# A change to a kernel

A Trainium2 kernel in raw Bass. Each change is traced through the code before it is run; then its result is given, and at the end why.

## The inputs

From the reference program:

~~~python
kernel_name = 'mk_adaln_ffn_d2_seqx_r4_790d44'
~~~

The reference program's inputs, by name, type and shape:

~~~text
x: float32 [4, 512, 512]
fside_BxSxS_0: float32 [4, 512, 512]
cond_512: float32 [4, 128]
L0_cond_w: float32 [512]
L0_cond_u: float32 [512]
L0_ffn_router_scale: float32 [512]
L0_ffn_gate_w: float32 [512, 8]
L0_ffn_gate_up: float32 [8, 512, 1024]
L0_ffn_down: float32 [8, 512, 512]
L0_ffn_per_expert_scale: float32 [8]
L1_cond_w: float32 [512]
L1_cond_u: float32 [512]
L1_ffn_Wg: float32 [512, 8]
L1_ffn_w1: float32 [8, 512, 2048]
L1_ffn_w2: float32 [8, 2048, 512]
~~~

## The kernel

This version passes the check below. Parts that the changes do not touch are left out, as marked.

~~~python
from contextlib import ExitStack
import numpy as np
import concourse.bass as bass
from concourse import mybir
F32 = mybir.dt.float32
F32R = mybir.dt.float32r
BF16 = mybir.dt.bfloat16
I32 = mybir.dt.int32
U32 = mybir.dt.uint32
ALU = mybir.AluOpType
ACT = mybir.ActivationFunctionType
AX = mybir.AxisListType
P = 128
B, T, D = 4, 512, 512
S = B * T
NT = S // P
KD = D // P
TB = T // P
E = 8
NQ = B * KD
F0 = 512
F1 = 2048
CAP = 640
NG = 40
NTAB = NG + 4
ROWS = E * CAP
PADROWS = ROWS + CAP
HC = 256
NC1 = F1 // HC
W3, W4, WB = 3 * P, 4 * P, CAP - 3 * P
PART = ((0, W4), (W4, WB))
LIM = (W3, W4)
TXR = 80
NST = CAP // TXR
NGRP = E * F1 // P // 4
ZW = PADROWS // P * D // (NQ - KD)
NZ = NQ - KD + 2
E30 = float(np.exp(np.float64(30.0)))
CLIP = 30.0
assert NG * P == ROWS and 2 * S // P + E - 1 <= NG
ROUTE_A, ROUTE_B = NT // 2 + 2, NT // 2 + 5
ROUTE = ((0, 0, NT), (1, 0, NT // 2), (1, NT // 2, NT))
def static_wait(eng, sem, value):
    if isinstance(value, int) and value <= 0:
        return
    eng.wait_ge(sem, value)
def adaln_moe_kernel(nc, x, fs_t, params, rowpar, gu, dn, wc, out):
    ctx = ExitStack()
    with ctx:
        def sb(name, shape, dt):
            return ctx.enter_context(nc.sbuf_tensor(name, shape, dt))
        def sem(name):
            return ctx.enter_context(nc.semaphore(name))
        disp = nc.dram_tensor("disp", (PADROWS, D), F32, kind="Internal").ap()
        ybuf = [nc.dram_tensor(f"ybuf{l}", (ROWS + P, D), F32, kind="Internal").ap() for l in range(2)]
        ek_d = nc.dram_tensor("ek_d", (NQ, P, T), F32, kind="Internal").ap()
        eu_d = nc.dram_tensor("eu_d", (NQ, P, T), F32, kind="Internal").ap()
        ratio_d = nc.dram_tensor("ratio_d", (NQ, P, TB, P), F32, kind="Internal").ap()
# ... lines 59 to 97 left out
        cmp_m = sb("cmp_m", [P, E, NT], F32)
# ... lines 99 to 101 left out
        cmp_t = sb("cmp_t", [P, NTAB, E], F32)
        eidf = sb("eidf", [P, NTAB], F32)
        eidi = sb("eidi", [P, NTAB], I32)
        chgi = sb("chgi", [P, NTAB], I32)
# ... lines 106 to 117 left out
        def at(kb, name, shape, dt):
            nbytes = int(np.prod(shape[1:])) * (2 if dt == BF16 else 4)
            off = int(kb * 1024)
            assert arena0 + off + nbytes <= nc.sbuf_usable_end, (name, off + nbytes, nc.sbuf_usable_end - arena0)
            return nc.alloc_sbuf_tensor_at(name, shape, dt, offset=arena0 + off)
        h_rows = at(0, "h_rows", [P, NT, D], F32)
        x_rows = at(32, "x_rows", [P, NT, D], F32)
        zero = at(64, "zero", [P, ZW], F32)
        a_at = 72
        cA = {}
        for n, deep in (("kT", 2), ("e1", 2), ("e20", 2), ("e21", 2), ("ek", 2), ("ekv", 2), ("nb", 2), ("db", 2),
                        ("dv", 2), ("rat", 2), ("nf", 4), ("df", 4), ("dd", 4), ("r0", 4)):
            cA[n] = at(a_at, "A_" + n, [P, deep, T], F32)
            a_at += 2 * deep
        hT = at(a_at, "hT", [P, 2, KD, P], F32)
        sqj = at(a_at + 4, "sqj", [P, D], F32)
        wgh = [at(32 - 32 * i, f"wgh{i}", [P, KD, 2 * F0], F32R) for i in range(2)]
        wgl = [at(48 - 32 * i, f"wgl{i}", [P, KD, 2 * F0], F32R) for i in range(2)]
        wdh = [at(64 + 8 * i, f"wdh{i}", [P, KD, D], F32R) for i in range(2)]
        wdl = [at(80 + 8 * i, f"wdl{i}", [P, KD, D], F32R) for i in range(2)]
        xr = [at(96 + 2 * i, f"xr{i}", [P, D], F32) for i in range(2)]
        xth = [at(100 + 2 * i, f"xth{i}", [P, KD, P], F32R) for i in range(2)]
        xtl = [at(104 + 2 * i, f"xtl{i}", [P, KD, P], F32R) for i in range(2)]
        ga = at(108, "ga", [P, F0], F32)
        ath = [at(112 + 2 * i, f"ath{i}", [P, KD, P], F32R) for i in range(2)]
        atl = [at(116 + 2 * i, f"atl{i}", [P, KD, P], F32R) for i in range(2)]
        yb = [at(120 + 2 * i, f"yb{i}", [P, D], F32) for i in range(2)]
        rgu = [at(124 + 16 * i, f"rgu{i}", [P, KD, 2 * F0], F32) for i in range(2)]
        rdn = [at(156 + 8 * i, f"rdn{i}", [P, KD, D], F32) for i in range(2)]
# ... lines 147 to 165 left out
        def w1c(w, p):
            return w[p][:, 0:KD * HC].rearrange("p (k f) -> p k f", k=KD)
        def w2c(w, p):
            return w[p][:, KD * HC:].rearrange("p (s d) -> p s d", s=2)
        bank = [ctx.enter_context(nc.psum_tensor(f"bank{i}", [P, 512], F32)) for i in range(8)]
        TR = [bank[0], bank[1]]
        HTB = [bank[2], bank[3]]
        LGS, RK, TOT = [bank[4], bank[4], bank[7]], bank[5], bank[6]
        GP, UP, TX, TA, YD, TRD = bank[0], bank[1], bank[2], bank[3], bank[4], bank[5]
        HB, TXF = [bank[5], bank[6]], bank[7]
        TXS = [bank[7], bank[6]]
        def quad(bk):
            return bk[:, :].rearrange("p (k f) -> p k f", k=4)
# ... lines 179 to 214 left out
        d_gu, d_gelu, d_act = sem("D_gate_up_done"), sem("D_gelu"), sem("D_act")
        d_ta, d_ah, d_al = sem("D_act_turned"), sem("D_actT_hi"), sem("D_actT_lo")
        d_dn, d_ye = sem("D_down_done"), sem("D_y_copied")
# ... lines 218 to 233 left out
        f_h, f_hh, f_hl = sem("F_hidden"), sem("F_hidden_hi"), sem("F_hidden_lo")
# ... lines 235 to 239 left out
        def stage_ended(eng, s, of=5):
            eng.drain().then_inc(s, 1)
            eng.wait_ge(s, of)
        block = ctx.enter_context(nc.Block())
        @block.sync
        def _(sp):
            sp.dma_start(par[:, :], params).then_inc(s_par, 16)
            sp.dma_start(rowp[:, :], rowpar.partition_broadcast(P)).then_inc(s_par, 16)
            def load_k(b, ct):
                p, q = ct % 2, b * KD + ct
                static_wait(sp, s_dv, q - 1)
                static_wait(sp, s_e21, q - 1)
                sp.dma_start(cA["kT"][:, p, :], fs_t[q]).then_inc(s_kin[p], 16)
            def store_e(b, ct):
                p, q = ct % 2, b * KD + ct
                sp.wait_ge(s_ek, q + 1)
                sp.dma_start(ek_d[q], cA["ek"][:, p, :]).then_inc(s_eko[p], 16)
                sp.wait_ge(s_e21, q + 1)
                sp.dma_start(eu_d[q], cA["e21"][:, p, :]).then_inc(s_euo[p], 16)
            def load_x(b):
                sp.dma_start(x_rows[:, b * TB:(b + 1) * TB, :], x[b * TB:(b + 1) * TB].rearrange("j p d -> p j d"))\
                  .then_inc(s_x, 16)
# ... lines 262 to 275 left out
            def stage_a(b):
                for ct in range(KD):
                    load_k(b, ct)
                    store_e(b if ct >= 2 else b - 1, (ct + 2) % KD)
                    sp.dma_start(flat[:, bass.ds(((b - 1) * KD + ct) * ZW, ZW)], zero[:, 0:ZW]).then_inc(s_zout, 16)
# ... lines 281 to 289 left out
            def load_gu(t, p):
                e = sp.value_load(eidi[0:1, bass.ds(t, 1)], min_val=0, max_val=E - 1)
                c = sp.value_load(chgi[0:1, bass.ds(t, 1)], min_val=0, max_val=1)
                static_wait(sp, d_lgu, t - 1)
                sp.dma_start(rgu[p][:, :, :].rearrange("p k f -> p (k f)"),
                             gu[bass.ds(e, 1)].rearrange("o p f -> (o p) f"), cond=c,
                             bounds_check="skip_entire_dma").then_inc(d_rgu[p], 16)
            def load_dn(t, p):
                e = sp.value_load(eidi[0:1, bass.ds(t, 1)], min_val=0, max_val=E - 1)
                c = sp.value_load(chgi[0:1, bass.ds(t, 1)], min_val=0, max_val=1)
                static_wait(sp, d_ldn, t - 1)
                sp.dma_start(rdn[p][:, :, :].rearrange("p k f -> p (k f)"),
                             dn[bass.ds(e, 1)].rearrange("o p f -> (o p) f"), cond=c,
                             bounds_check="skip_entire_dma").then_inc(d_rdn[p], 16)
            def load_rows(t, p):
                static_wait(sp, d_tx, t - 1)
                sp.dma_start(xr[p][:, :], disp[bass.ds(t * P, P), :]).then_inc(d_xr[p], 16)
# ... lines 307 to 319 left out
            def stage_d(i, more_chunks):
                for p in range(2):
                    load_rows(2 * i + p + 3, 1 - p)
                    if p == 1 and more_chunks:
                        sp.wait_ge(c_num, i + 1)
                        sp.wait_ge(c_db, i + 1)
                        for n, src in (("kT", fs_t), ("ek", ek_d), ("e21", eu_d)):
                            sp.dma_start(cD[n][:, :], src[i + 1]).then_inc(c_in, 16)
                    load_gu(2 * i + p + 4, p)
                    load_dn(2 * i + p + 3, 1 - p)
# ... lines 330 to 333 left out
            for p in range(2):
                sp.wait_ge(d_rgu[p], 16 * (NG // 2 + 1))
                sp.wait_ge(d_rdn[p], 16 * (NG // 2 + 1 - p))
                sp.wait_ge(d_xr[p], 16 * (NG // 2 + 1 - p))
            stage_ended(sp, end_d)
            for j in range(NT):
# ... lines 340 to 349 left out
            def load_w(c, src, p):
                static_wait(sp, f_wl2, c - 1)
                sp.dma_start(wrw[p][:, :], wc[src]).then_inc(f_w[p], 16)
            def load_xg(st, p):
                static_wait(sp, f_tx, st - 1)
                sp.dma_start(xg[p][:, :], disp[bass.ds(st * TXR, TXR), :]).then_inc(f_xg[p], 16)
            load_w(0, 0, 0)
            load_xg(0, 0)
# ... lines 358 to 361 left out
            def stage_f(G, last):
                for p in range(2):
                    load_xg(NST + 2 * G + p, p)
                for p in range(2):
                    load_w(2 * G + 2 + p, 2 * G + p if last else 2 * G + 2 + p, p)
# ... lines 367 to 379 left out
        def _(pl):
# ... lines 381 to 386 left out
            g.memset(tick[:, :], 0.0).then_inc(s_const, 1)
            g.iota(vali[:, :], [[1, NTAB]], base=0, channel_multiplier=0).then_inc(s_const, 1)
            pl.wait_ge(s_const, 6)
            g.affine_select(out=ident[:, :], in_=ident[:, :], compare_op=ALU.not_equal, fill=1.0, base=0,
# ... lines 391 to 395 left out
            g.tensor_copy(iota_e[:, :], iota_t[:, 0:E]).then_inc(s_const, 1)
            g.tensor_scalar(iota_m[:, :], iota_t[:, 0:NT], float(P), None, ALU.mult).then_inc(s_const, 1)
            def carry_wait(c):
                g.tensor_tensor(tick[0:1, c:c + 1], tick[0:1, 0:1], tick[0:1, 0:1], ALU.add)
            def inverse_check(q, n):
                pl.wait_ge(s_r0, q + 1)
                g.tensor_tensor(cA["df"][:, n, :], cA["dd"][:, n, :], cA["r0"][:, n, :], ALU.mult).then_inc(s_t, 1)
# ... lines 403 to 425 left out
            def scatter(n):
                l, j0, j1 = ROUTE[n]
                pl.wait_ge(s_slot, n + 1)
                pl.wait_ge(s_zout, 16 * NZ)
                if l == 0:
                    stage_ended(pl, end_c[l])
                for k in range(2):
                    for j in range(j0, j1):
                        g.indirect_dma_start(disp[0:ROWS, :], bass.IndirectOffsetOnAxis(slot[l][:, k, j:j + 1], 0),
                                             h_rows[:, j, :], None, bounds_check=ROWS - 1, oob_is_err=False)\
                         .then_inc(s_sc[l], 16)
                if j1 == NT:
                    pl.wait_ge(s_sc[l], 16 * 2 * NT)
            scatter(0)
            def lo_dn(t, p):
                c = pl.value_load(chgi[0:1, bass.ds(t, 1)], min_val=0, max_val=1)
                pl.wait_ge(d_hdn, t + 1)
                static_wait(pl, d_ldn, t)
                carry_wait(7)
                with pl.If(c):
                    g.tensor_tensor(wdl[p][:, :, :], rdn[p][:, :, :], wdh[p][:, :, :].bitcast(F32), ALU.subtract)
                g.tensor_copy(tick[0:1, 8:9], tick[0:1, 0:1]).then_inc(d_ldn, 1)
            lo_dn(0, 0)
            def stage_d(i, cond):
                if cond:
                    pl.wait_ge(c_dd, i + 1)
                    g.tensor_tensor(cD["e21"][:, :], cD["dd"][:, :], cD["kT"][:, :], ALU.mult).then_inc(c_dv, 1)
                    pl.wait_ge(c_nb, i + 1)
                    g.tensor_tensor(cD["nf"][:, :], cD["nf"][:, :], cD["nb"][:, :], ALU.add).then_inc(c_s1, 1)
                lo_dn(2 * i + 1, 1)
                if cond:
                    pl.wait_ge(c_db, i + 1)
                    g.tensor_tensor(cD["df"][:, :], cD["df"][:, :], cD["db"][:, :], ALU.add).then_inc(c_s2, 1)
                    pl.wait_ge(c_s2, i + 1)
                    g.tensor_tensor(cD["dd"][:, :], cD["df"][:, :], cD["dd"][:, :], ALU.add).then_inc(c_den, 1)
                lo_dn(2 * i + 2, 0)
            with pl.Fori(0, NQ) as i:
# ... lines 463 to 466 left out
            def gather(l):
                for j in range(NT):
                    n = j % 4
                    for k, dst in ((0, y1g), (1, y2g)):
                        if l == 0 and j >= 4:
                            pl.wait_ge(e_p if k == 0 else e_x1, j - 3)
                        if l == 1 and j >= 4:
                            pl.wait_ge(g_o, 2 * (j - 4) + 1 + k)
                        g.indirect_dma_start(dst[n][:, :], None, ybuf[l][:, :],
                                             bass.IndirectOffsetOnAxis(slot[l][:, k, j:j + 1], 0),
                                             bounds_check=ROWS + P - 1, oob_is_err=False)\
                         .then_inc(e_g[k][n], 16)
# ... lines 479 to 482 left out
            def lo_w(part, wh_sem, wl_sem, c, p):
                pl.wait_ge(wh_sem, c + 1)
                g.tensor_tensor(part(wcl, p), part(wrw, p), part(wch, p).bitcast(F32), ALU.subtract)\
                 .then_inc(wl_sem, 1)
# ... lines 487 to 497 left out
        def _(act):
# ... lines 499 to 506 left out
            def route_tile(l, j, n):
                p = n % 2
                act.wait_ge(s_ht, NT * l + j + 1)
                s.activation(hT[:, p, :, :], quad(HTB[p]), ACT.Copy).then_inc(s_hte, 1)
                if l == 0:
                    static_wait(act, s_sq, j)
                    s.activation(sqj[:, :], h_rows[:, j, :], ACT.Square, accum_out=ssq[:, bass.ds(j, 1)])\
                     .then_inc(s_sq, 1)
            def exps(b, ct):
                p, q = ct % 2, b * KD + ct
                act.wait_ge(s_kin[p], 16 * (2 * b + ct // 2 + 1))
                static_wait(act, s_ekv, q - 1)
                s.activation(cA["e1"][:, p, :], cA["kT"][:, p, :], ACT.Exp).then_inc(s_e1, 1)
                static_wait(act, s_dd, q - 1)
                s.activation(cA["e20"][:, p, :], cA["kT"][:, p, :], ACT.Exp,
                             bias=u_col[0][:, ct:ct + 1]).then_inc(s_e20, 1)
                static_wait(act, s_euo[p], 16 * (2 * b + ct // 2))
                s.activation(cA["e21"][:, p, :], cA["kT"][:, p, :], ACT.Exp,
                             bias=u_col[1][:, ct:ct + 1]).then_inc(s_e21, 1)
            def first_inverse(q, n):
                act.wait_ge(s_dm, q + 1)
                s.activation(cA["r0"][:, n, :], cA["dd"][:, n, :], ACT.Ln).then_inc(s_ln, 1)
                act.wait_ge(s_ln, q + 1)
                s.activation(cA["r0"][:, n, :], cA["r0"][:, n, :], ACT.Exp, scale=-1.0).then_inc(s_r0, 1)
# ... lines 531 to 551 left out
            def softmax(n):
                l, j0, j1 = ROUTE[n]
                act.wait_ge(s_lx, n + 1)
                s.activation(ex[:, j0:j1, :], lgs[:, j0:j1, :], ACT.Exp).then_inc(s_ex, 1)
                if j1 == NT:
                    stage_ended(act, end_c[l])
            act.wait_ge(s_ms, 1)
            s.activation(rms[:, :], rstd[:, :], ACT.Sqrt).then_inc(s_rms, 1)
            softmax(0)
            def hi_gu(t, p, n_in):
                c = act.value_load(chgi[0:1, bass.ds(t, 1)], min_val=0, max_val=1)
                act.wait_ge(d_rgu[p], 16 * n_in)
                static_wait(act, d_gu, t - 1)
                static_wait(act, d_hgu, t)
                s.activation(tick[0:1, 1:2], tick[0:1, 0:1], ACT.Copy)
                with act.If(c):
                    s.activation(wgh[p][:, :, :], rgu[p][:, :, :], ACT.Copy)
                s.activation(tick[0:1, 2:3], tick[0:1, 0:1], ACT.Copy).then_inc(d_hgu, 1)
            def hi_dn(t, p, n_in):
                c = act.value_load(chgi[0:1, bass.ds(t, 1)], min_val=0, max_val=1)
                act.wait_ge(d_rdn[p], 16 * n_in)
                static_wait(act, d_dn, t - 1)
                static_wait(act, d_hdn, t)
                s.activation(tick[0:1, 3:4], tick[0:1, 0:1], ACT.Copy)
                with act.If(c):
                    s.activation(wdh[p][:, :, :], rdn[p][:, :, :], ACT.Copy)
                s.activation(tick[0:1, 4:5], tick[0:1, 0:1], ACT.Copy).then_inc(d_hdn, 1)
            def hi_x(t, p):
                act.wait_ge(d_tx, t + 1)
                s.activation(xth[p][:, :, :], quad(TX), ACT.Copy).then_inc(d_xh, 1)
            hi_gu(0, 0, 1)
            hi_dn(0, 0, 1)
            hi_x(0, 0)
            act.wait_ge(s_sc[0], 16 * 2 * NT)
            hi_gu(1, 1, 1)
            def store_y(t, p):
                act.wait_ge(d_dn, t + 1)
                s.activation(yb[p][:, :], YD[:, :], ACT.Copy).then_inc(d_ye, 1)
                act.wait_ge(d_ye, t + 1)
                act.dma_start(ybuf[0][bass.ds(t * P, P), :], yb[p][:, :]).then_inc(d_yo[p], 16)
            def stage_d(i, first, turn):
                for p in range(2):
                    t = 2 * i + p
                    hi_x(t + 1, 1 - p)
                    act.wait_ge(d_gu, t + 1)
                    s.activation(ga[:, :], GP[:, :], ACT.Gelu).then_inc(d_gelu, 1)
                    hi_gu(t + 2, p, i + 2)
                    if not (first and p == 0):
                        store_y(t - 1, 1 - p)
                    static_wait(act, d_yo[p], 16 * i)
                    act.wait_ge(d_ta, t + 1)
                    s.activation(ath[p][:, :, :], quad(TA), ACT.Copy).then_inc(d_ah, 1)
                    if p == 0 and turn:
                        act.wait_ge(c_tr, i - 1)
                        s.activation(rtb[:, :, :], quad(TRD), ACT.Copy).then_inc(c_rt, 1)
                        act.wait_ge(c_rt, i - 1)
                        act.dma_start(ratio_d[i - 2], rtb[:, :, :]).then_inc(c_out, 16)
                    hi_dn(t + 1, 1 - p, i + 1 + p)
                    if p == 1 and turn:
                        act.wait_ge(c_out, 16 * (i - 1))
# ... lines 612 to 618 left out
            for p in range(2):
                act.wait_ge(d_yo[p], 16 * NG // 2)
            stage_ended(act, end_d)
            for j in range(NT):
# ... lines 623 to 632 left out
            def hi_xg(st, par_next, cols, txb):
                act.wait_ge(f_tx, st + 1)
                s.activation(XTh[:, par_next, :, cols], txb[:, 0:4 * TXR].rearrange("p (k f) -> p k f", k=KD),
                             ACT.Copy).then_inc(f_xh, 1)
            def hi_w(part, wh_sem, c, p, n_in):
                act.wait_ge(f_w[p], 16 * n_in)
                s.activation(part(wch, p), part(wrw, p), ACT.Copy).then_inc(wh_sem, 1)
            def hi_h(f, p):
                act.wait_ge(f_h, f + 1)
                for h, (c, n) in enumerate(PART):
                    s.activation(hth[p][:, c:c + n], HB[h][:, 0:n], ACT.Relu).then_inc(f_hh, 1)
            hi_w(w1c, f_wh1, 0, 0, 1)
            for st in range(NST):
                hi_xg(st, 0, slice(st * TXR, (st + 1) * TXR), TXS[st % 2])
            hi_w(w2c, f_wh2, 0, 0, 1)
            hi_w(w1c, f_wh1, 1, 1, 1)
            hi_h(0, 0)
            def stage_f(e, g, ep, last):
                G = 4 * e + g
                for q in range(4):
# ... lines 653 to 663 left out
                if last:
                    act.wait_ge(f_y, 4 * G + 4)
                    for j in range(5):
                        if j == 0 and ep == 1:
                            act.wait_ge(f_yo, 80 * e)
                        s.activation(yo[j][:, :], bank[j][:, :], ACT.Copy).then_inc(f_ye, 1)
                    for j in range(5):
                        act.wait_ge(f_ye, 5 * e + j + 1)
                        act.dma_start(ybuf[1][bass.ds(e * CAP + j * P, P), :], yo[j][:, :]).then_inc(f_yo, 16)
            with act.Fori(0, E // 2) as e2:
                for ep in range(2):
# ... lines 675 to 681 left out
        def _(pe):
            m = nc.tensor
            def turn_rows(bank_, rows, np_=P, width=P):
                for k in range(KD):
                    last = m.transpose(bank_[:, k * width:(k + 1) * width], rows(k), ident[0:np_, 0:np_])
                return last
            def turn_h(l, j):
                static_wait(pe, s_hte, NT * l + j - 1)
                turn_rows(HTB[j % 2], lambda k: h_rows[:, j, k * P:(k + 1) * P]).then_inc(s_ht, 1)
            def logits(l, j):
                pe.wait_ge(s_hte, NT * l + j + 1)
                w = gate0s if l == 0 else gate[1]
                LG = LGS[0 if l == 0 else 1 if j < NT // 2 else 2]
                for k in range(KD):
                    last = m.matmul(LG[:, j * E:(j + 1) * E], hT[:, j % 2, k, :], w[:, k, :],
                                    start=(k == 0), stop=(k == KD - 1))
                last.then_inc(s_lg, 1)
# ... lines 699 to 725 left out
            stage_ended(pe, end_c[0])
            def turn_x(t, p, n_in):
                pe.wait_ge(d_xr[p], 16 * n_in)
                static_wait(pe, d_xl, t)
                turn_rows(TX, lambda k: xr[p][:, k * P:(k + 1) * P]).then_inc(d_tx, 1)
            def products(p, a_hi, a_lo, w_hi, w_lo, accs, width):
                for k in range(KD):
                    for n, (a, w) in enumerate(((a_hi, w_hi), (a_hi, w_lo), (a_lo, w_hi))):
                        for h, acc in enumerate(accs):
                            yield (acc[:, :], a[p][:, k, :], w[p][:, k, h * width:(h + 1) * width],
                                   k == 0 and n == 0, k == KD - 1 and n == 2)
            def if_rows(t, terms, n_last, done):
                terms = list(terms)
                with pe.If(t):
                    for o, a, w, start, stop in terms[:-n_last]:
                        m.matmul(o, a, w, start=start, stop=stop, skip_group_check=True)
                for o, a, w, start, stop in terms[-n_last:]:
                    last = m.matmul(o, a, w, start=start, stop=stop, skip_group_check=True)
                last.then_inc(done, 1)
            def hidden(t, p):
                some = pe.value_load(vali[0:1, bass.ds(t, 1)], min_val=0, max_val=1)
                pe.wait_ge(d_xl, t + 1)
                pe.wait_ge(d_lgu, t + 1)
                if_rows(some, products(p, xth, xtl, wgh, wgl, (GP, UP), F0), 2, d_gu)
            def turn_act(t):
                pe.wait_ge(d_act, t + 1)
                turn_rows(TA, lambda k: ga[:, k * P:(k + 1) * P]).then_inc(d_ta, 1)
            def down(t, p):
                some = pe.value_load(vali[0:1, bass.ds(t, 1)], min_val=0, max_val=1)
                pe.wait_ge(d_al, t + 1)
                pe.wait_ge(d_ldn, t + 1)
                static_wait(pe, d_ye, t)
                if_rows(some, products(p, ath, atl, wdh, wdl, (YD,), D), 1, d_dn)
            turn_x(0, 0, 1)
            def stage_d(i, first, turn):
                for p in range(2):
                    t = 2 * i + p
                    turn_x(t + 1, 1 - p, i + 1 + p)
                    hidden(t, p)
                    if not (first and p == 0):
                        down(t - 1, 1 - p)
                    turn_act(t)
                    if p == 0 and turn:
                        pe.wait_ge(c_rat, i - 1)
                        turn_rows(TRD, lambda j: cD["rat"][:, j * P:(j + 1) * P]).then_inc(c_tr, 1)
# ... lines 771 to 784 left out
                if j == ROUTE_B - 2:
                    ranks(1)
            ranks(2)
            stage_ended(pe, end_c[1])
            def turn_xg(st, p, n_in, txb, before):
                pe.wait_ge(f_xg[p], 16 * n_in)
                static_wait(pe, f_xl, before)
                turn_rows(txb, lambda k: xg[p][:, k * P:(k + 1) * P], TXR, TXR).then_inc(f_tx, 1)
            def hidden1(f, sub, wp, xp, four, five, not_four):
                static_wait(pe, f_hl, 2 * f)
                def part(h, c, n):
                    for k in range(KD):
                        for i, (w, a) in enumerate(((wch, XTh), (wch, XTl), (wcl, XTh))):
                            last = m.matmul(HB[h][:, 0:n], w1c(w, wp)[:, k, sub * P:(sub + 1) * P],
                                            a[:, xp, k, c:c + n], start=(k == 0 and i == 0),
                                            stop=(k == KD - 1 and i == 2), skip_group_check=True)
                    return last
                with pe.If(five):
                    part(1, W3, WB)
                with pe.If(four):
                    part(0, 0, W4).then_inc(f_h, 1)
                with pe.If(not_four):
                    part(0, 0, W3).then_inc(f_h, 1)
            def y_part(f, sub, wp, hp, zeroed, four, five, not_four):
                pe.wait_ge(f_hl, 2 * f + 2)
                if zeroed is not None:
                    pe.wait_ge(f_yz, zeroed)
                def rows(j, c):
                    for a, w in ((hth, wch), (hth, wcl), (htl, wch)):
                        last = m.matmul(bank[j][:, :], a[hp][:, c:c + P], w2c(w, wp)[:, sub, :],
                                        start=False, stop=False, skip_group_check=True)
                    return last
# ... lines 817 to 824 left out
            def row_counts(e):
                return [pe.value_load(more[0:1, n, bass.ds(e, 1)], min_val=0, max_val=1) for n in range(3)]
# ... lines 827 to 831 left out
            def stage_f(e, g, ep, last, now, after):
                G = 4 * e + g
# ... lines 834 to 860 left out
        def _(dve):
# ... lines 862 to 865 left out
            dve.wait_ge(s_aset, 1)
            v.tensor_scalar(half[:, :], tf[:, :], 0.5, 0.5, ALU.mult, ALU.add).then_inc(s_vset, 1)
            v.tensor_scalar(gsc[:, :], tf[:, :], -0.2, -0.8, ALU.mult, ALU.add).then_inc(s_vset, 1)
            dve.wait_ge(s_aset, 4)
            dve.wait_ge(s_vset, 3)
# ... lines 871 to 878 left out
            def scan(dst, src, d, reverse):
                st = slice(None, None, -1) if reverse else slice(None)
                return v.tensor_tensor_scan(dst[:, st], d.to_broadcast([P, T]), src[:, st], 0.0,
                                            ALU.mult, ALU.add)
            def scans(b, ct):
# ... lines 884 to 886 left out
                static_wait(dve, s_eko[p], 16 * (2 * b + ct // 2))
                v.tensor_scalar(cA["ek"][:, p, :], cA["e1"][:, p, :], E30, None, ALU.min).then_inc(s_ek, 1)
                v.scalar_tensor_tensor(cA["ekv"][:, p, :], cA["e1"][:, p, :], E30, cA["kT"][:, p, :],
                                       ALU.min, ALU.mult).then_inc(s_ekv, 1)
                dve.wait_ge(s_ek, q + 1)
                dve.wait_ge(s_e20, q + 1)
                v.scalar_tensor_tensor(cA["dd"][:, ct, :], cA["e20"][:, p, :], E30, cA["ek"][:, p, :],
                                       ALU.min, ALU.subtract).then_inc(s_dd, 1)
                dve.wait_ge(s_ekv, q + 1)
                scan(cA["nf"][:, ct, :], cA["ekv"][:, p, :], d, False).then_inc(s_nf, 1)
# ... lines 897 to 899 left out
            def num_den(q, ct):
                dve.wait_ge(s_s1, q + 1)
                v.tensor_tensor(cA["nf"][:, ct, :], cA["nf"][:, ct, :], cA["dv"][:, ct % 2, :], ALU.add)\
                 .then_inc(s_num, 1)
                dve.wait_ge(s_den, q + 1)
                v.tensor_scalar(cA["dd"][:, ct, :], cA["dd"][:, ct, :], 1e-8, None, ALU.max).then_inc(s_dm, 1)
            def ratio(q, ct):
                dve.wait_ge(s_r0, q + 1)
                dve.wait_ge(s_num, q + 1)
                v.tensor_tensor(cA["nf"][:, ct, :], cA["nf"][:, ct, :], cA["r0"][:, ct, :], ALU.mult).then_inc(s_a, 1)
                dve.wait_ge(s_a, q + 1)
                dve.wait_ge(s_t, q + 1)
                v.scalar_tensor_tensor(cA["rat"][:, ct % 2, :], cA["df"][:, ct, :], 2.0, cA["nf"][:, ct, :],
                                       ALU.subtract, ALU.mult).then_inc(s_rat, 1)
            def h_part(b, ct):
                q = b * KD + ct
                dve.wait_ge(s_tr, q + 1)
                rows = bass.ds(b * TB, TB)
                v.scalar_tensor_tensor(h_rows[:, rows, ct * P:(ct + 1) * P], x_rows[:, rows, ct * P:(ct + 1) * P],
                                       gsc[:, bass.ds(b, 1)], quad(TR[ct % 2]), ALU.mult, ALU.mult)\
                 .then_inc(s_h, 1)
# ... lines 921 to 944 left out
            def link(ins):
                steps[0] += 1
                ins.then_inc(s_vr, 1)
                dve.wait_ge(s_vr, steps[0])
            def over_e(a):
                return a.unsqueeze(2).to_broadcast([P, a.shape[1], E])
            def choose(n):
# ... lines 952 to 955 left out
                if l == 0:
                    dve.wait_ge(s_sq, NT)
                    v.tensor_scalar(rstd[:, :], ssq[:, :], 1.0 / D, 1e-6, ALU.mult, ALU.add).then_inc(s_ms, 1)
                    dve.wait_ge(s_rms, 1)
                    link(v.reciprocal(rstd[:, :], rms[:, :]))
# ... lines 961 to 963 left out
                link(v.tensor_reduce(mx[:, js], lgs[:, js, :], AX.X, ALU.max))
                v.tensor_tensor(lgs[:, js, :], lgs[:, js, :], over_e(mx[:, js]), ALU.subtract).then_inc(s_lx, 1)
                dve.wait_ge(s_ex, n + 1)
                link(v.tensor_reduce(sm[:, js], ex[:, js, :], AX.X, ALU.add))
# ... lines 968 to 979 left out
                link(last)
                v.tensor_tensor(msk[:, js, :], oh[:, 0, js, :], oh[:, 1, js, :], ALU.add).then_inc(s_mk, 1)
            def place(n):
                l, j0, j1 = ROUTE[n]
# ... lines 984 to 986 left out
                if l == 0:
                    link(v.tensor_copy(tot[:, :], TOT[:, 0:E]))
                    link(v.tensor_tensor(cmp_m[:, :, :], tot[:, :].unsqueeze(2).to_broadcast([P, E, NT]),
                                         iota_m[:, :].unsqueeze(1).to_broadcast([P, E, NT]), ALU.is_gt))
                    link(v.tensor_reduce(ntile[:, :], cmp_m[:, :, :], AX.X, ALU.add))
                    link(v.tensor_tensor_scan(ends[:, :], one8[:, :], ntile[:, :], 0.0, ALU.mult, ALU.add))
                    link(v.tensor_tensor(base[:, :], ends[:, :], ntile[:, :], ALU.subtract))
                    link(v.tensor_scalar(base[:, :], base[:, :], float(P), None, ALU.mult))
                    link(v.tensor_tensor(pos[:, :, :], rank, base[:, :].unsqueeze(1).to_broadcast([P, NT, E]), ALU.add))
                    link(v.tensor_tensor(cmp_t[:, :, :], ends[:, :].unsqueeze(1).to_broadcast([P, NTAB, E]),
                                         iota_t[:, :].unsqueeze(2).to_broadcast([P, NTAB, E]), ALU.is_le))
                    link(v.tensor_reduce(eidf[:, :], cmp_t[:, :, :], AX.X, ALU.add))
                    link(v.tensor_scalar(eidf[:, :], eidf[:, :], float(E - 1), None, ALU.min))
                    v.tensor_copy(eidi[:, :], eidf[:, :])
                    link(v.memset(chgi[:, :], 1))
                    v.tensor_tensor(chgi[:, 2:NG], eidf[:, 2:NG], eidf[:, 0:NG - 2], ALU.not_equal)
                    v.tensor_tensor(vali[:, :], iota_t[:, :], ends[:, E - 1:E].to_broadcast([P, NTAB]), ALU.is_lt)
                    link(v.memset(chgi[:, NG:NTAB], 0))
                else:
                    link(v.tensor_copy(pos[:, js, :], rank))
                if l == 1 and j1 == NT:
                    link(v.memset(moref[:, :, :], 0.0))
                    for n in range(2):
                        last = v.tensor_scalar(moref[:, n, 0:E], TOT[:, 0:E], float(LIM[n]), None, ALU.is_gt)
                    link(last)
# ... lines 1012 to 1042 left out
                        last = v.tensor_tensor(wtok[:, k, js], top[:, js, k], kept[:, k, js], ALU.mult)
                    link(last)
                v.tensor_copy(slot[l][:, :, js], slotf[:, :, js]).then_inc(s_slot, 1)
                if j1 == NT:
                    stage_ended(dve, end_c[l])
            choose(0)
            place(0)
            def lo_gu(t, p):
                c = dve.value_load(chgi[0:1, bass.ds(t, 1)], min_val=0, max_val=1)
                dve.wait_ge(d_hgu, t + 1)
                static_wait(dve, d_lgu, t)
                v.tensor_copy(tick[0:1, 5:6], tick[0:1, 0:1])
                with dve.If(c):
                    v.tensor_tensor(wgl[p][:, :, :], rgu[p][:, :, :], wgh[p][:, :, :].bitcast(F32), ALU.subtract)
                v.tensor_copy(tick[0:1, 6:7], tick[0:1, 0:1]).then_inc(d_lgu, 1)
            def lo_x(t, p):
                dve.wait_ge(d_xh, t + 1)
                v.tensor_tensor(xtl[p][:, :, :], quad(TX), xth[p][:, :, :].bitcast(F32), ALU.subtract)\
                 .then_inc(d_xl, 1)
            def terms(q):
                dve.wait_ge(c_in, 48 * (q + 1))
                v.tensor_tensor(cD["df"][:, :], cD["ek"][:, :], cD["kT"][:, :], ALU.mult).then_inc(c_ekv, 1)
                static_wait(dve, c_dm, q)
                v.scalar_tensor_tensor(cD["dd"][:, :], cD["e21"][:, :], E30, cD["ek"][:, :],
                                       ALU.min, ALU.subtract).then_inc(c_dd, 1)
            def scans_num(q):
                d = dec[:, 1, :, :].rearrange("p b c -> p (b c)")[:, bass.ds(q, 1)]
                static_wait(dve, c_num, q)
                dve.wait_ge(c_ekv, q + 1)
                scan(cD["nf"], cD["df"], d, False).then_inc(c_nf, 1)
                scan(cD["nb"], cD["df"], d, True).then_inc(c_nb, 1)
            def scans_den(q):
                d = dec[:, 1, :, :].rearrange("p b c -> p (b c)")[:, bass.ds(q, 1)]
                dve.wait_ge(c_nb, q + 1)
                scan(cD["df"], cD["ek"], d, False).then_inc(c_df, 1)
                scan(cD["db"], cD["ek"], d, True).then_inc(c_db, 1)
            def num(q):
                dve.wait_ge(c_s1, q + 1)
                static_wait(dve, c_rat, q)
                v.tensor_tensor(cD["num"][:, :], cD["nf"][:, :], cD["e21"][:, :], ALU.add).then_inc(c_num, 1)
            def bound(q):
                dve.wait_ge(c_den, q + 1)
                v.tensor_scalar(cD["inv"][:, :], cD["dd"][:, :], 1e-8, None, ALU.max).then_inc(c_dm, 1)
            def inverse(q):
                dve.wait_ge(c_dm, q + 1)
                v.reciprocal(cD["inv"][:, :], cD["inv"][:, :]).then_inc(c_inv, 1)
            def ratio1(q):
                dve.wait_ge(c_inv, q + 1)
                static_wait(dve, c_tr, q)
                v.scalar_tensor_tensor(cD["rat"][:, :], cD["num"][:, :], -1.0, cD["inv"][:, :],
                                       ALU.mult, ALU.mult).then_inc(c_rat, 1)
# ... lines 1094 to 1096 left out
            def stage_d(i, cond, fin):
                for p in range(2):
                    t = 2 * i + p
                    lo_x(t + 1, 1 - p)
                    dve.wait_ge(d_gelu, t + 1)
                    v.tensor_tensor(ga[:, :], ga[:, :], UP[:, :], ALU.mult).then_inc(d_act, 1)
                    if p == 0 and fin:
                        bound(i - 1)
                        inverse(i - 1)
                    if p == 1 and cond:
                        scans_num(i)
                        scans_den(i)
                    if p == 1 and fin:
                        ratio1(i - 1)
                    dve.wait_ge(d_ah, t + 1)
                    v.tensor_tensor(atl[p][:, :, :], quad(TA), ath[p][:, :, :].bitcast(F32), ALU.subtract)\
                     .then_inc(d_al, 1)
                    if p == 1 and cond:
                        num(i)
                    lo_gu(t + 2, p)
                    if p == 0 and cond:
                        terms(i)
# ... lines 1119 to 1125 left out
            def h1(j):
                dve.wait_ge(e_sg, j + 1)
                dve.wait_ge(e_r[j % 4], 16 * (j // 4 + 1))
                v.scalar_tensor_tensor(h_rows[:, j, :], sgx[j % 2][:, :], gsc[:, j // TB:j // TB + 1],
                                       rin[j % 4][:, :], ALU.mult, ALU.mult).then_inc(e_h, 1)
            for j in range(NT):
# ... lines 1132 to 1134 left out
                v.scalar_tensor_tensor(xpt[j % 2][:, :], y1g[n][:, :], wtok[:, 0, j:j + 1], xin[n][:, :],
                                       ALU.mult, ALU.add).then_inc(e_p, 1)
                dve.wait_ge(e_p, j + 1)
                dve.wait_ge(e_g[1][n], 16 * (j // 4 + 1))
                v.scalar_tensor_tensor(x_rows[:, j, :], y2g[n][:, :], wtok[:, 1, j:j + 1], xpt[j % 2][:, :],
                                       ALU.mult, ALU.add).then_inc(e_x1, 1)
                if j >= 1:
                    h1(j - 1)
# ... lines 1143 to 1149 left out
            def lo_xg(st, par_next, cols, txb):
                dve.wait_ge(f_xh, st + 1)
                v.tensor_tensor(XTl[:, par_next, :, cols], txb[:, 0:4 * TXR].rearrange("p (k f) -> p k f", k=KD),
                                XTh[:, par_next, :, cols].bitcast(F32), ALU.subtract).then_inc(f_xl, 1)
            def lo_h(f, p):
                for h, (c, n) in enumerate(PART):
                    dve.wait_ge(f_hh, 2 * f + h + 1)
                    v.scalar_tensor_tensor(htl[p][:, c:c + n], HB[h][:, 0:n], 0.0, hth[p][:, c:c + n].bitcast(F32),
                                           ALU.max, ALU.subtract).then_inc(f_hl, 1)
            for j in range(5):
                v.memset(bank[j][:, :], 0.0).then_inc(f_yz, 1)
# ... lines 1161 to 1163 left out
            def stage_f(e, g, ep, last):
                G = 4 * e + g
                for q in range(4):
                    if q % 2 == 0:
                        lo_xg(NST + 2 * G + q // 2, 1 - ep, bass.ds((2 * g + q // 2) * TXR, TXR), TXF)
                    lo_h(4 * G + q + 1, (q + 1) % 2)
                if last:
                    for j in range(5):
                        dve.wait_ge(f_ye, 5 * e + j + 1)
                        v.memset(bank[j][:, :], 0.0).then_inc(f_yz, 1)
# ... lines 1174 to 1180 left out
            for j in range(NT):
# ... lines 1182 to 1185 left out
                v.scalar_tensor_tensor(osb[n][:, :], y1g[n][:, :], wtok[:, 0, j:j + 1], x_rows[:, j, :],
                                       ALU.mult, ALU.add).then_inc(g_o, 1)
                dve.wait_ge(g_o, 2 * j + 1)
                dve.wait_ge(e_g[1][n], 16 * (NT // 4 + j // 4 + 1))
                v.scalar_tensor_tensor(osb[n][:, :], y2g[n][:, :], wtok[:, 1, j:j + 1], osb[n][:, :],
                                       ALU.mult, ALU.add).then_inc(g_o, 1)
def kernel(x, fside_BxSxS_0, cond_512, L0_cond_w, L0_cond_u, L0_ffn_router_scale, L0_ffn_gate_w,
           L0_ffn_gate_up, L0_ffn_down, L0_ffn_per_expert_scale, L1_cond_w, L1_cond_u, L1_ffn_Wg,
# ... lines 1194 to 1196 left out
    def cols(a):
        return np.asarray(a).reshape(KD, P).T
    def gates(a):
        return np.asarray(a).reshape(KD, P, E).transpose(1, 0, 2).reshape(P, KD * E)
    def blocks(a, k):
        a = np.asarray(a)
        return a.reshape(a.shape[0], k, P, a.shape[2]).transpose(0, 2, 1, 3).reshape(a.shape[0], P, -1)
# ... lines 1204 to 1217 left out
    args = [nc.dram_tensor(n, a.shape, mybir.dt.from_np(a.dtype), kind="ExternalInput").ap()
            for n, a in arrays.items()]
    out = nc.dram_tensor("out", (NT, P, D), F32, kind="ExternalOutput").ap()
# ... lines 1221 to 1224 left out
~~~

## The check

Each version is built for the chip and then run in the instruction-level simulator with its race detector on. The run must end, and the outputs must be finite and agree with the reference within bounds. A version can fail by a data race, a semaphore race, a deadlock, NaN or inf, wrong values, a read of memory that it has not written, or a refusal by the build. The simulator fills memory that was never written with NaN and refuses most reads of bytes that still belong to an earlier tile.

## Change 1, to the kernel above

~~~diff
--- before.py
+++ after.py
@@ -131,10 +131,11 @@
             a_at += 2 * deep
         hT = at(a_at, "hT", [P, 2, KD, P], F32)
         sqj = at(a_at + 4, "sqj", [P, D], F32)
-        wgh = [at(32 - 32 * i, f"wgh{i}", [P, KD, 2 * F0], F32R) for i in range(2)]
-        wgl = [at(48 - 32 * i, f"wgl{i}", [P, KD, 2 * F0], F32R) for i in range(2)]
-        wdh = [at(64 + 8 * i, f"wdh{i}", [P, KD, D], F32R) for i in range(2)]
-        wdl = [at(80 + 8 * i, f"wdl{i}", [P, KD, D], F32R) for i in range(2)]
+        wgu = at(0, "wgu", [P, 4, KD, 2 * F0], F32R)
+        wdn = at(64, "wdn", [P, 4, KD, D], F32R)
+        def place_of(w, n):
+            return w[:, bass.ds(n, 1), :, :].rearrange("p o k f -> p (o k) f")
+        wplace = cmp_m[:, :, :].rearrange("p e j -> p (e j)")[:, 0:NTAB].bitcast(I32)
         xr = [at(96 + 2 * i, f"xr{i}", [P, D], F32) for i in range(2)]
         xth = [at(100 + 2 * i, f"xth{i}", [P, KD, P], F32R) for i in range(2)]
         xtl = [at(104 + 2 * i, f"xtl{i}", [P, KD, P], F32R) for i in range(2)]
@@ -439,11 +440,12 @@
             scatter(0)
             def lo_dn(t, p):
                 c = pl.value_load(chgi[0:1, bass.ds(t, 1)], min_val=0, max_val=1)
+                n = pl.value_load(wplace[0:1, bass.ds(t, 1)], min_val=0, max_val=2)
                 pl.wait_ge(d_hdn, t + 1)
                 static_wait(pl, d_ldn, t)
                 carry_wait(7)
                 with pl.If(c):
-                    g.tensor_tensor(wdl[p][:, :, :], rdn[p][:, :, :], wdh[p][:, :, :].bitcast(F32), ALU.subtract)
+                    g.tensor_tensor(place_of(wdn, n + 1), rdn[p][:, :, :], place_of(wdn, n).bitcast(F32), ALU.subtract)
                 g.tensor_copy(tick[0:1, 8:9], tick[0:1, 0:1]).then_inc(d_ldn, 1)
             lo_dn(0, 0)
             def stage_d(i, cond):
@@ -560,21 +562,23 @@
             softmax(0)
             def hi_gu(t, p, n_in):
                 c = act.value_load(chgi[0:1, bass.ds(t, 1)], min_val=0, max_val=1)
+                n = act.value_load(wplace[0:1, bass.ds(t, 1)], min_val=0, max_val=2)
                 act.wait_ge(d_rgu[p], 16 * n_in)
                 static_wait(act, d_gu, t - 1)
                 static_wait(act, d_hgu, t)
                 s.activation(tick[0:1, 1:2], tick[0:1, 0:1], ACT.Copy)
                 with act.If(c):
-                    s.activation(wgh[p][:, :, :], rgu[p][:, :, :], ACT.Copy)
+                    s.activation(place_of(wgu, n), rgu[p][:, :, :], ACT.Copy)
                 s.activation(tick[0:1, 2:3], tick[0:1, 0:1], ACT.Copy).then_inc(d_hgu, 1)
             def hi_dn(t, p, n_in):
                 c = act.value_load(chgi[0:1, bass.ds(t, 1)], min_val=0, max_val=1)
+                n = act.value_load(wplace[0:1, bass.ds(t, 1)], min_val=0, max_val=2)
                 act.wait_ge(d_rdn[p], 16 * n_in)
                 static_wait(act, d_dn, t - 1)
                 static_wait(act, d_hdn, t)
                 s.activation(tick[0:1, 3:4], tick[0:1, 0:1], ACT.Copy)
                 with act.If(c):
-                    s.activation(wdh[p][:, :, :], rdn[p][:, :, :], ACT.Copy)
+                    s.activation(place_of(wdn, n), rdn[p][:, :, :], ACT.Copy)
                 s.activation(tick[0:1, 4:5], tick[0:1, 0:1], ACT.Copy).then_inc(d_hdn, 1)
             def hi_x(t, p):
                 act.wait_ge(d_tx, t + 1)
@@ -732,7 +736,7 @@
                 for k in range(KD):
                     for n, (a, w) in enumerate(((a_hi, w_hi), (a_hi, w_lo), (a_lo, w_hi))):
                         for h, acc in enumerate(accs):
-                            yield (acc[:, :], a[p][:, k, :], w[p][:, k, h * width:(h + 1) * width],
+                            yield (acc[:, :], a[p][:, k, :], w[:, k, h * width:(h + 1) * width],
                                    k == 0 and n == 0, k == KD - 1 and n == 2)
             def if_rows(t, terms, n_last, done):
                 terms = list(terms)
@@ -744,18 +748,20 @@
                 last.then_inc(done, 1)
             def hidden(t, p):
                 some = pe.value_load(vali[0:1, bass.ds(t, 1)], min_val=0, max_val=1)
+                n = pe.value_load(wplace[0:1, bass.ds(t, 1)], min_val=0, max_val=2)
                 pe.wait_ge(d_xl, t + 1)
                 pe.wait_ge(d_lgu, t + 1)
-                if_rows(some, products(p, xth, xtl, wgh, wgl, (GP, UP), F0), 2, d_gu)
+                if_rows(some, products(p, xth, xtl, place_of(wgu, n), place_of(wgu, n + 1), (GP, UP), F0), 2, d_gu)
             def turn_act(t):
                 pe.wait_ge(d_act, t + 1)
                 turn_rows(TA, lambda k: ga[:, k * P:(k + 1) * P]).then_inc(d_ta, 1)
             def down(t, p):
                 some = pe.value_load(vali[0:1, bass.ds(t, 1)], min_val=0, max_val=1)
+                n = pe.value_load(wplace[0:1, bass.ds(t, 1)], min_val=0, max_val=2)
                 pe.wait_ge(d_al, t + 1)
                 pe.wait_ge(d_ldn, t + 1)
                 static_wait(pe, d_ye, t)
-                if_rows(some, products(p, ath, atl, wdh, wdl, (YD,), D), 1, d_dn)
+                if_rows(some, products(p, ath, atl, place_of(wdn, n), place_of(wdn, n + 1), (YD,), D), 1, d_dn)
             turn_x(0, 0, 1)
             def stage_d(i, first, turn):
                 for p in range(2):
@@ -791,7 +797,6 @@
                 static_wait(pe, f_xl, before)
                 turn_rows(txb, lambda k: xg[p][:, k * P:(k + 1) * P], TXR, TXR).then_inc(f_tx, 1)
             def hidden1(f, sub, wp, xp, four, five, not_four):
-                static_wait(pe, f_hl, 2 * f)
                 def part(h, c, n):
                     for k in range(KD):
                         for i, (w, a) in enumerate(((wch, XTh), (wch, XTl), (wcl, XTh))):
@@ -800,7 +805,9 @@
                                             stop=(k == KD - 1 and i == 2), skip_group_check=True)
                     return last
                 with pe.If(five):
+                    static_wait(pe, f_hl, 2 * f)
                     part(1, W3, WB)
+                static_wait(pe, f_hl, 2 * f - 1)
                 with pe.If(four):
                     part(0, 0, W4).then_inc(f_h, 1)
                 with pe.If(not_four):
@@ -996,10 +1003,16 @@
                     link(v.tensor_tensor(cmp_t[:, :, :], ends[:, :].unsqueeze(1).to_broadcast([P, NTAB, E]),
                                          iota_t[:, :].unsqueeze(2).to_broadcast([P, NTAB, E]), ALU.is_le))
                     link(v.tensor_reduce(eidf[:, :], cmp_t[:, :, :], AX.X, ALU.add))
+                    sign = cmp_t[:, :, 0:3]
                     link(v.tensor_scalar(eidf[:, :], eidf[:, :], float(E - 1), None, ALU.min))
                     v.tensor_copy(eidi[:, :], eidf[:, :])
                     link(v.memset(chgi[:, :], 1))
-                    v.tensor_tensor(chgi[:, 2:NG], eidf[:, 2:NG], eidf[:, 0:NG - 2], ALU.not_equal)
+                    v.tensor_tensor(chgi[:, 1:NG], eidf[:, 1:NG], eidf[:, 0:NG - 1], ALU.not_equal)
+                    link(v.memset(sign[:, :, :], 0.0))
+                    link(v.tensor_tensor(sign[:, 1:NG, 0], eidf[:, 1:NG], eidf[:, 0:NG - 1], ALU.not_equal))
+                    link(v.tensor_scalar(sign[:, :, 0], sign[:, :, 0], -2.0, 1.0, ALU.mult, ALU.add))
+                    link(v.tensor_tensor_scan(sign[:, :, 2], sign[:, :, 0], sign[:, :, 1], 1.0, ALU.mult, ALU.add))
+                    v.tensor_scalar(wplace, sign[:, :, 2], 1.0, None, ALU.add)
                     v.tensor_tensor(vali[:, :], iota_t[:, :], ends[:, E - 1:E].to_broadcast([P, NTAB]), ALU.is_lt)
                     link(v.memset(chgi[:, NG:NTAB], 0))
                 else:
@@ -1049,11 +1062,12 @@
             place(0)
             def lo_gu(t, p):
                 c = dve.value_load(chgi[0:1, bass.ds(t, 1)], min_val=0, max_val=1)
+                n = dve.value_load(wplace[0:1, bass.ds(t, 1)], min_val=0, max_val=2)
                 dve.wait_ge(d_hgu, t + 1)
                 static_wait(dve, d_lgu, t)
                 v.tensor_copy(tick[0:1, 5:6], tick[0:1, 0:1])
                 with dve.If(c):
-                    v.tensor_tensor(wgl[p][:, :, :], rgu[p][:, :, :], wgh[p][:, :, :].bitcast(F32), ALU.subtract)
+                    v.tensor_tensor(place_of(wgu, n + 1), rgu[p][:, :, :], place_of(wgu, n).bitcast(F32), ALU.subtract)
                 v.tensor_copy(tick[0:1, 6:7], tick[0:1, 0:1]).then_inc(d_lgu, 1)
             def lo_x(t, p):
                 dve.wait_ge(d_xh, t + 1)
~~~

### Trace

1. The diff, hunk by hunk.
   - Arena: `wgh`/`wgl` become `wgu` [P,4,KD,1024] at 0 KiB, and `wdh`/`wdl` become `wdn` [P,4,KD,512] at 64 KiB. `place_of` slices one place, and `wplace` aliases the first 44 words of `cmp_m` as int32.
   - `lo_dn`, `hi_gu`, `hi_dn`, `hidden`, `down`, `lo_gu`: each loads `n`, with hi at place n and lo at n + 1.
   - `products`: `w[p][...]` becomes `w[...]`.
   - `hidden1`: the wait on `f_hl` is split, 2f for HB[1] and 2f - 1 for HB[0].
   - `place`: `chgi` compares with tile t-1, and a scan makes `wplace` using `sign`, a view of `cmp_t`.

2. Space. One place of `wgu` is 4·1024·4 = 16 KiB, so four fill 0..64. One place of `wdn` is 4·512·4 = 8 KiB, so four fill 64..96. `xr` still begins at 96. The old tensors covered the same 96 KiB, so nothing grows. `wplace` needs 44 of the 8·16 = 128 words of `cmp_m`.

3. Is `wplace` computed correctly? The memset zeroes columns 0..2 of `sign`. Column 0 gets `not_equal` for t = 1..39, then x·(-2) + 1 gives +1 for unchanged and -1 for changed. At t = 0 and t = 40..43 it is +1. The scan computes state = sign·state + 0 from 1.0, the form already used for `ends`. With eid = 0,0,1,2 the states are 1,1,-1,1, and adding 1 gives 2,2,0,2. Only 0 and 2 occur, within `max_val=2`, and n + 1 is at most 3 of four places.

4. Are these VectorE steps ordered? `cmp_t` was last read by the linked `tensor_reduce` into `eidf`, and `cmp_m` by the linked reduce into `ntile`. Each step of the `sign` chain is linked. The write of `wplace` is unlinked, but no printed VectorE instruction reads it next. VectorE later drains in `stage_ended(dve, end_c[l])`, and the other engines load it after their own `end_c` meetings (SP never reads it). `chgi[:, 1:NG]` follows a linked memset, and the last memset touches 40..43 only. Operands are SBUF fp32, with int32 outputs at word-aligned addresses. Lines 1012-1042 are left out, so a use of `cmp_m` there cannot be checked.

5. Do raw loads match the new `chgi`? `load_gu(t, p)` reads `chgi[t]` and fills `rgu[t % 2]`; `hi_gu` and `lo_gu` for the same t read the same flag and the same p. When tile 1 repeats the expert of tile 0, nothing is loaded or split, and `hidden(1)` reads place 2, which tile 0 filled. Semaphore counts do not depend on the flag in the Python code: ticks stand outside the Ifs, and the skipped DMA keeps the completion count that the original waits already used. `rgu[p]` is refilled after `d_lgu >= t - 1`, so the split of t-2 is done.

6. Can a new place be overwritten while still read? A changed t takes the place opposite to t-1. The last tile that used it is at most t-2. `hi_gu` waits `d_gu >= t - 1`, which means tiles 0..t-2 finished. First change at t = 1: place 0, never used by weights. t = 2 changed again: place 2, with `d_gu >= 1`, so tile 0 is finished. Middle, t = 20: `d_gu >= 19` covers tile 18. Last, t = 39: `d_gu >= 38` covers tile 37. The earlier `lo_gu` reads are covered because `hidden` waited on `d_lgu`. `hi_dn` has `d_dn >= t - 1` in the same form. Each lo waits on its hi count t + 1.

7. Does an unchanged tile see finished weights? `hidden(t)` waits `d_lgu >= t + 1`. The tick that raises it follows every earlier subtract on VectorE, a strict FIFO queue, and each tick's count is awaited by the next `lo_gu`. For `wdn`, Pool subtracts span all partitions and the final tick alone proves only its own core in the first place. The Trainium skill's GPSIMD reference warns that consecutive Pool instructions are no barrier between Q7 cores. The tick pattern after the If is unchanged, though the question stays open on silicon; the simulated subtract of a changed tile still precedes the same increment that `down` waits on.

8. What lived in the first places? Tile 0 now uses `wgu` places 2 and 3, 32..64 KiB: exactly the old `wgh0` and `wgl0`, over `x_rows`. Place 0 and 1 overlie `h_rows`, which the scatter DMAs read. The earliest write there is `hi_gu(1, 1, 1)`, after `act.wait_ge(s_sc[0], 16 * 2 * NT)`. `lo_gu(1)` follows through `d_hgu`.

9. `wdn` for tile 0 moves to 80..96, over `e20`, `e21`, `ek` and `ekv`; old `wdh0` was at 64. The stores of `ek` and `e21` by SP could still read there. Old `wdl0` at 80..88 already overlaid `e21`, and both old tile-1 buffers reached further. Whether SP waits `s_eko` and `s_euo` before `end_c` lies in lines 262-289, not printed. Nothing printed shows a missing wait. The `zero` stores at 64..72 are awaited by Pool before the meeting.

10. Are the accesses legal? `place_of` keeps the partition in dim 0 and merges o (size 1) with k, giving [P,4,F], equal to `rgu` and `rdn`. Matmul slices are [P,512] of F32R, outputs are one bank each, and bitcasts join equal sizes. Register-offset operands already occur (`h_rows[:, rows, ...]`). For an invalid tile, the unconditional last matmuls read places already written, since t = 0 always has `chgi` 1 and later places follow changes. How address expressions are held across an If is builder behaviour not printed.

11. Does the split wait leave HB exposed? `lo_h(f-1)` increments `f_hl` to 2f - 1 after reading HB[0] and to 2f after HB[1]. Each was preceded by `f_hh`, so ScalarE has read too. With `five`, the 2f wait precedes writing bank 6. Without it, only bank 5 is written after 2f - 1, while VectorE may still read bank 6: different banks. f = 0: no wait, as before. f = 1: thresholds 2 and 1. Last f = 128: 256 and 255. All increments are from VectorE in order.

12. Does anything else rest on the removed full wait? `hi_h(f)` rewrites `hth[f % 2]`, last read on VectorE by `lo_h(f-2)`, whose count 2f - 2 is below 2f - 1. PE reads in `y_part` are in program order, and it waits 2f + 2 itself. The rotation in `stage_f` is partly left out.

13. Weighing: no printed line yields a fault. The riskiest access is the weight split into the alternating place, closed by `static_wait(act, d_gu, t - 1)` and its `d_dn` twin. Remaining risk is the unprinted SP waits, `cmp_m` reuse and expressions inside Ifs. The forecast is a pass.

Verdict before the run: it passes the check (chance of passing: 77 in 100).

### Result

The version failed with a data race.

~~~text
PsumBankConflict: PSUM bank conflict (core 0): Activation READ(bank6) and the earlier DVE READ(bank6) both use PSUM bank 6, partitions 0-31, and nothing orders them: the earlier instruction is DVE instruction #885 and engine Activation is only synchronized with DVE instructions through #884.
Prior Instruction I-9841 : DVE TensorScalarPtr wait:S[F_hidden_hi]>=R[DVE_tmp_9838] out=[dt.float32r@htl1_128_set+512:[[768, 128], [1, 256]]] in=[dt.float32@bank6_set:[[512, 128], [1, 256]], 0, dt.float32@hth1_126_set+512:[[768, 128], [1, 256]]] op0=AluOpType.max reverse0=False op1=AluOpType.subtract reverse1=False apply_transpose=False is_tensor_scalar_addr=False is_scalar_tensor_tensor=True is_tensor_tensor_scan=False negate_second_output=False  update:S[F_hidden_lo]++1
Current Instruction I-3469 : ACT Activation out=[dt.float32r@hth0_125_set+512:[[768, 128], [1, 256]]] in=[dt.float32@bank6_set:[[512, 128], [1, 256]], 0, 1, 0] func=ActivationFunctionType.Relu  update:S[F_hidden_hi]++1
~~~

## Trying a fix

The message names two reads of bank 6, which is `HB[1]`: the earlier DVE instruction #885 is the second half of `lo_h(f-1)`, and the Activation is the second Relu of `hi_h(f)`. Activation is synchronized with DVE only through #884. `hi_h` reads `HB[1]` whether `five` holds or not, and waits only on `f_h`. When `five` is false, PE passes `static_wait(pe, f_hl, 2 * f - 1)`, fills `HB[0]` and raises `f_h` while `lo_h(f-1)` may still read bank 6. The removed full wait at 2f had carried that order through PE. A repair has to put count 2f before the second Relu. A wait in `hi_h` supplies this and keeps the early PE start; moving it back to PE would undo the split.

~~~diff
--- before.py
+++ after.py
@@ -645,4 +645,6 @@
                 act.wait_ge(f_h, f + 1)
                 for h, (c, n) in enumerate(PART):
+                    if h == 1:
+                        static_wait(act, f_hl, 2 * f)
                     s.activation(hth[p][:, c:c + n], HB[h][:, 0:n], ACT.Relu).then_inc(f_hh, 1)
             hi_w(w1c, f_wh1, 0, 0, 1)
~~~

Count 2f is raised by the second half of `lo_h(f-1)`, so both reads of bank 6 become ordered. That half needs `f_hh` at 2f, already raised by `hi_h(f-1)`, so no cycle forms. At f = 0 no wait is emitted. `lo_h(f)` may raise 2f + 1 beside the new wait, but after the increments it counts, on the same engine. Register use on ScalarE and faults later in the run remain; both look small. Chance of passing: 88 in 100.

The patched version passed the check.

The run confirms that count 2f in front of the second Relu of `hi_h` closes the race, and no further fault showed in the simulator; the patched version was not run on a chip. The claim that no cycle forms also rested on the order of ScalarE's calls in `stage_f`, partly in the left-out lines 653 to 663; the run ended without a deadlock. The patch cures the fault. It keeps TensorE's early start at 2f - 1, which applies where `five` is false, and gives up only the overlap of ScalarE's second Relu with VectorE's last read of the same bank.

## Why change 1 failed

The deciding rule stands in the Trainium skill's PSUM page, and the message agrees: two engines may not touch one PSUM bank and quadrant at once, reads against reads included. Before the change, the full `static_wait(pe, f_hl, 2 * f)` protected these lines, because `f_h` carried its order on to ScalarE. That page measured a ScalarE read together with a VectorE read as raising an error and returning wrong data, so an overlap would harm a chip.

The trace in hindsight. Step 11 went wrong. It asked whether the split wait left HB exposed, then said "Without it, only bank 5 is written after 2f - 1, while VectorE may still read bank 6: different banks." It looked only at TensorE's writes. `f_h` also releases ScalarE, and the printed `hi_h` loops over both entries of `PART` with no test of `five`. Following `f_h` to its waiter would have shown a bank 6 read at 2f - 1.

Step 12 asked what else rested on the full wait but tested only the reuse of `hth` and TensorE's own reads, not ScalarE's PSUM reads. Step 13 then called the weight split the riskiest access, and its "no printed line yields a fault" is false: `hidden1`, `hi_h` and `lo_h` are all printed. The patched version leaves `hidden1` as the change made it and passes.

Step 7's remark that the final Pool tick "proves only its own core" is unsupported: the Trainium skill's GPSIMD page makes an instruction's completion wait for all eight cores, idle ones included. Step 9's "both old tile-1 buffers reached further" is false for `wdh1`, at 72..80. The arithmetic of steps 3, 6 and 8 holds.

To carry over. When a wait is lowered or moved into an If, follow the semaphore incremented after it to each waiter, and list every bank that waiter touches, whichever branch is taken. Count reads by two engines of one PSUM bank and quadrant as a conflict when nothing orders them.
